# A change to a kernel

A Trainium2 kernel in Tile. Each change is traced through the code before it is run; then its result is given, and at the end why.

## The inputs

From the reference program:

~~~python
kernel_name = 'mk_xattn_seq_d4_seqx_r4_43d468'
~~~

The reference program's inputs, by name, type and shape:

~~~text
x: float32 [32, 112, 256]
ctx_1024: float32 [32, 375, 256]
L0_xattn_wq: float32 [1024, 256]
L0_xattn_wk: float32 [256, 256]
L0_xattn_wv: float32 [256, 256]
L0_xattn_wo: float32 [256, 1024]
L0_xattn_gq: float32 [256]
L0_xattn_gkv: float32 [256]
L1_xattn_ln1_g: float32 [256]
L1_xattn_ln1_b: float32 [256]
L1_xattn_ln2_g: float32 [256]
L1_xattn_ln2_b: float32 [256]
L1_xattn_ln3_g: float32 [256]
L1_xattn_ln3_b: float32 [256]
L1_xattn_a1_wq: float32 [256, 256]
L1_xattn_a1_wk: float32 [256, 256]
L1_xattn_a1_wv: float32 [256, 256]
L1_xattn_a1_wo: float32 [256, 256]
L1_xattn_a1_bo: float32 [256]
L1_xattn_a2_wq: float32 [256, 256]
L1_xattn_a2_wk: float32 [256, 256]
L1_xattn_a2_wv: float32 [256, 256]
L1_xattn_a2_wo: float32 [256, 256]
L1_xattn_a2_bo: float32 [256]
L1_xattn_ff_w1: float32 [256, 2048]
L1_xattn_ff_b1: float32 [2048]
L1_xattn_ff_w2: float32 [1024, 256]
L1_xattn_ff_b2: float32 [256]
L1_xattn_d_q1: float32 [1]
L1_xattn_d_k1: float32 [1]
L1_xattn_d_v1: float32 [1]
L1_xattn_d_w1: float32 [1]
L1_xattn_d_q2: float32 [1]
L1_xattn_d_k2: float32 [1]
L1_xattn_d_v2: float32 [1]
L1_xattn_d_w2: float32 [1]
L2_xattn_ln1_w: float32 [256]
L2_xattn_ln1_b: float32 [256]
L2_xattn_ln2_w: float32 [256]
L2_xattn_ln2_b: float32 [256]
L2_xattn_Wq: float32 [16, 64, 256]
L2_xattn_Wk: float32 [16, 64, 256]
L2_xattn_Wv: float32 [16, 64, 256]
L2_xattn_Wproj: float32 [256, 1024]
L2_xattn_bproj: float32 [256]
L2_xattn_W1: float32 [1024, 256]
L2_xattn_b1: float32 [1024]
L2_xattn_W2: float32 [256, 1024]
L2_xattn_b2: float32 [256]
L3_xattn_mq_w: float32 [16, 256, 16]
L3_xattn_mq_b: float32 [16, 16]
L3_xattn_mk_w: float32 [16, 256, 16]
L3_xattn_mk_b: float32 [16, 16]
L3_xattn_mv_w: float32 [16, 256, 16]
L3_xattn_mv_b: float32 [16, 16]
L3_xattn_m_proj_w: float32 [256, 256]
L3_xattn_m_proj_b: float32 [256]
L3_xattn_cq_w: float32 [16, 256, 16]
L3_xattn_cq_b: float32 [16, 16]
L3_xattn_ck_w: float32 [16, 256, 16]
L3_xattn_ck_b: float32 [16, 16]
L3_xattn_cv_w: float32 [16, 256, 16]
L3_xattn_cv_b: float32 [16, 16]
L3_xattn_c_proj_w: float32 [256, 256]
L3_xattn_c_proj_b: float32 [256]
L3_xattn_f_w1: float32 [256, 1024]
L3_xattn_f_b1: float32 [1024]
L3_xattn_f_w2: float32 [1024, 256]
L3_xattn_f_b2: float32 [256]
L3_xattn_ln1_g: float32 [256]
L3_xattn_ln1_b: float32 [256]
L3_xattn_ln2_g: float32 [256]
L3_xattn_ln2_b: float32 [256]
L3_xattn_ln3_g: float32 [256]
L3_xattn_ln3_b: float32 [256]
~~~

## The kernel

This version passes the check below. Parts that the changes do not touch are left out, as marked.

~~~python
from contextlib import ExitStack
import concourse.bass as bass
import concourse.tile as tile
from concourse import mybir
from concourse.masks import make_identity
from concourse._compat import with_exitstack
F32 = mybir.dt.float32
F32R = mybir.dt.float32r
BF16 = mybir.dt.bfloat16
AF = mybir.ActivationFunctionType
ALU = mybir.AluOpType
AX = mybir.AxisListType
PSUM = bass.MemoryType.PSUM
DRAM = bass.MemoryType.DRAM
S = 112
T = 375
TE = 376
TB = 125
D = 256
EPS = 1e-5
MAGIC = 12582912.0
NEG = -1.0e30
SWEEPS = ["l0x", "l1s", "l1x", "l1f", "l2x", "l2f", "l3s", "l3x", "l3f"]
PAIRS = [("l0x", "l1s"), ("l1x", "l1f"), ("l2x",), ("l2f", "l3s"), ("l3x", "l3f")]
SPAN = dict(l0x=26, l1s=8, l1x=14, l1f=8, l2x=38, l2f=6, l3s=11, l3x=20, l3f=6)
GB = 2
class Slot:
    def __init__(self, a, r=None, b=None, c=None):
        self.st = [a, r, b, c, None]
class Unit:
    def __init__(self):
        self.atoms, self.slots = [], []
        self.needs = ()
class Weights(dict):
    def __missing__(self, key):
        while key not in self:
            self.step()
        return self[key]
def mm_cost(n, m, passes):
    return passes * max(n, 2 * m) / 2.4
class Kern:
    BUFS = dict(w=8, x=11, xh=4, ki=4, s1=9, sm=32, ot=7, qt=3, pp2=3, k3=11, h=3, qs=2, k6=5)
    PBUFS = dict(sc=3, ps1=4, acc=1)
    LAGS = dict(
# ... lines 45 to 54 left out
    LEAD = dict(
# ... lines 56 to 65 left out
    EARLY = 4
    HORIZON = dict(l0x=8, l1s=8, l1x=11, l1f=11, l2x=16, l2f=1, l3s=19, l3x=14, l3f=9)
    PARTS = dict(l0x=3, l1s=3, l1x=3, l1f=6, l2x=3, l2f=3, l3s=2, l3x=1, l3f=4)
    SCTAG = dict(l1x=("ps1", "sc"), l3x=("sc", "sc"))
    TWICE = ()
    SHARE = {
# ... lines 72 to 89 left out
    SHARES = dict(
# ... lines 91 to 95 left out
    def __init__(self, ctx, tc, A, out, B, sweeps):
# ... lines 97 to 99 left out
        self.cp = ctx.enter_context(tc.tile_pool(name="cp", bufs=1))
        self.wp = ctx.enter_context(tc.tile_pool(name="wp", bufs=1))
        self.sp = ctx.enter_context(tc.tile_pool(name="sp", bufs=1))
        self.pp = ctx.enter_context(tc.tile_pool(name="pp", bufs=1, space=PSUM))
        self.dp = ctx.enter_context(tc.tile_pool(name="dp", bufs=1, space=DRAM))
# ... lines 105 to 107 left out
        c = lambda name, shape, dt: self.cp.tile(shape, dt, name=name, tag=name)
# ... lines 109 to 135 left out
    def t(self, shape, dt, tag, bufs=None):
        self.uid += 1
        return self.sp.tile(shape, dt, tag=tag, name=f"{tag}_{self.uid}", bufs=bufs or self.BUFS[tag])
    def ps(self, shape, tag="ps1", dt=F32):
        self.uid += 1
        return self.pp.tile(shape, dt, tag=tag, name=f"{tag}_{self.uid}", bufs=self.PBUFS[tag])
    def dram(self, shape, dt, tag, bufs):
        self.uid += 1
        return self.dp.tile(shape, dt, tag=tag, name=f"{tag}_{self.uid}", bufs=bufs)
    def turn(self, kind, pool=True):
        w = self.SHARE.get((self.cur, kind), self.SHARES[kind])
        t = self.turns.setdefault((self.cur, kind), [0.0] * 3)
        for e in range(3):
            t[e] += w[e]
        e = t.index(max(t))
        t[e] -= sum(w)
        return e
    def eng(self, kind):
        return (None, self.nc.vector, self.nc.gpsimd)[self.turn(kind)]
    def copy(self, kind, out, in_):
        e = self.turn(kind)
        if e == 0:
            self.nc.scalar.activation(out, in_, AF.Identity)
        elif e == 1:
            self.nc.vector.tensor_copy(out, in_)
        else:
            self.nc.gpsimd.tensor_copy(out, in_)
    def scale(self, kind, out, in_, by, plus=None):
        e = self.turn(kind)
        if e == 0:
            kw = {} if plus is None else dict(bias=self.magic[: in_.shape[0]] if plus is MAGIC else plus)
            self.nc.scalar.activation(out, in_, AF.Identity, scale=by, **kw)
        elif plus is not None:
            (self.nc.vector if e == 1 else self.nc.gpsimd).tensor_scalar(out, in_, by, plus, ALU.mult, ALU.add)
        elif e == 1:
            self.nc.vector.tensor_scalar(out, in_, by, None, ALU.mult)
        else:
            self.nc.gpsimd.tensor_scalar(out, in_, by, 1.0, ALU.mult, ALU.mult)
    def shift(self, kind, out, in_, by, func=AF.Identity):
        if self.turn(kind) == 0:
            self.nc.scalar.activation(out, in_, func, bias=by)
        elif func == AF.Relu:
            self.nc.vector.tensor_scalar(out, in_, by, 0.0, ALU.add, ALU.max)
        else:
            self.nc.vector.tensor_scalar(out, in_, by, None, ALU.add)
    def split(self, src, hi, lo, kinds=("split", "rest")):
        self.copy(kinds[0], hi, src)
        self.eng(kinds[1]).tensor_tensor(lo, src, hi.bitcast(F32), ALU.subtract)
    def mm3(self, out, lhs, rhs, start, stop):
        mm = self.nc.tensor.matmul
        mm(out, lhs(0), rhs(0), start=start, stop=False)
        mm(out, lhs(0), rhs(1), start=False, stop=False)
        mm(out, lhs(1), rhs(0), start=False, stop=stop)
    PARITY = ["L3_xattn_" + p + n for p in "mc" for n in ("wq", "wk", "q_b", "k_b")]
    def vec(self, name, ncol):
        t = self.t([128, ncol], F32, "vec_" + name, 1)
        if name in self.PARITY:
            a = self.A[name].rearrange("(m j d) -> j d m", j=2, d=16)
            for j in range(2):
                self.nc.sync.dma_start(t[:, j : j + 1], a[j].unsqueeze(2))
            return t
        self.nc.sync.dma_start(t, self.A[name].rearrange("(c p) -> p c", p=128))
        return t
    BIAS = dict(
# ... lines 200 to 202 left out
    def load_biases(self):
# ... lines 204 to 210 left out
        nc.gpsimd.memset(raw, 0.0)
        for n, name in enumerate(self.BIAS.values()):
            nc.sync.dma_start(raw[2 * n : 2 * n + 2], self.A[name].partition_broadcast(2))
        self.split(raw, hi, lo)
        nc.vector.tensor_scalar(raw, hi.bitcast(F32), self.parity[:, 0:1], None, ALU.mult)
        nc.vector.scalar_tensor_tensor(self.biases, lo, self.parity[:, 1:2], raw, ALU.mult, ALU.add)
    def bias_mm(self, s, out):
        n = list(self.BIAS).index(s)
        outs = [out] if len(out.shape) == 2 else [out[:, e, :] for e in range(out.shape[1])]
        for e, o in enumerate(outs):
            self.nc.tensor.matmul(o, self.pick[:, n : n + 1].to_broadcast([128, S]), self.biases, start=e == 0, stop=False)
    def scalar(self, name):
        t = self.t([128, 1], F32, "s_" + name, 1)
        self.nc.sync.dma_start(t, self.A[name].partition_broadcast(128))
        return t
    def wtile(self, r, *parts):
# ... lines 227 to 229 left out
        for pi, (key, src, k0, kc, n0, n, *by) in enumerate(parts):
            by = by[0] if by else 1.0
            for q, m in [(q, m) for q in range(kc) for m in range(0, n, 256)]:
                def load(first=pi == 0 and q == 0 and m == 0, o=o, kc=kc, src=src, k=k0 + q, m=m, n0=n0, n=n):
                    if first:
                        self.uid += 1
                        box["w"] = self.wp.tile([128, 2048], F32R, tag="w", name=f"w_{self.uid}", bufs=self.BUFS["w"])
                    v = box["w"][:, o : o + kc * n * 2].rearrange("p (k h n) -> p k h n", k=kc, h=2)
                    a = self.A[src].rearrange("(k p) n -> p k n", p=128)
                    raw = self.t([128, 256], F32, "xh")
                    self.nc.sync.dma_start(raw, a[:, k, n0 + m : n0 + m + 256])
                    return v, raw
                def cut(v, raw, q=q, m=m, src=src, key=key, done=q == kc - 1 and m + 256 >= n, by=by):
                    if by != 1.0:
                        self.nc.vector.tensor_scalar(raw, raw, by, None, ALU.mult)
                    hi, lo = v[:, q, 0, m : m + 256], v[:, q, 1, m : m + 256]
                    if src in self.PARITY:
                        raw = raw.rearrange("p (m j d) -> p j d m", j=2, d=16)
                        hi, lo = (z.rearrange("p (j d m) -> p j d m", j=2, d=16) for z in (hi, lo))
                    self.split(raw, hi, lo)
                    if done:
                        r[key] = v
# ... lines 252 to 254 left out
    def rtile(self, r, key, src, kc, n0, n):
        def load():
            self.uid += 1
            v = self.wp.tile([128, kc, n], F32, tag="w", name=f"w_{self.uid}", bufs=self.BUFS["w"])
            self.nc.sync.dma_start(v, self.A[src].rearrange("(k p) n -> p k n", p=128)[:, :, n0 : n0 + n])
            return (v,)
        def cut(v):
            r[key] = v
        return [(load, cut)]
# ... lines 264 to 294 left out
    def have_x(self, s, b):
        i = self.sweeps.index(s)
        return i == 0 or (i - 1, b) in self.xd
    def beside(self, i):
        return any(self.sweeps[i : i + 2] == list(p) for p in PAIRS) and self.sweeps[i] not in self.AGAIN
    AGAIN = ("l1x", "l1f")
    def load_x(self, s, b):
        i = self.sweeps.index(s)
        if i and self.beside(i - 1):
            return self.xd[i - 1, b]
        x = self.t([S, D], F32, "x")
        self.nc.sync.dma_start(x, self.A["x"][b] if i == 0 else self.xd[i - 1, b])
        return x
    def store_x(self, s, b, x):
        i = self.sweeps.index(s)
        if i == len(self.sweeps) - 1:
            self.nc.sync.dma_start(self.out[b], x)
        elif self.beside(i):
            self.xd[i, b] = x
        else:
            d = self.dram([S, D], F32, f"xd{b}", 2)
            self.nc.sync.dma_start(d, x)
            self.xd[i, b] = d
    def rstd(self, ve, n, p=S):
        r = self.t([128, n], F32, "sm")
        self.nc.gpsimd.tensor_tensor(r[:p], ve, self.nhalf[:p, :n], ALU.pow)
        return r
    def square(self, out, x, p):
        nc = self.nc
        if self.turn("sq") == 0:
            sq = self.t([p, D], F32, "xh")
            nc.scalar.activation(sq, x, AF.Square, scale=1.0 / 16.0, accum_out=out)
            return
        st = self.t([p, 6], F32, "sm")
        mv = self.t([p, 2], F32, "sm")
        nc.vector.bn_stats(st, x)
        nc.vector.bn_aggr(mv, st)
        nc.vector.scalar_tensor_tensor(out, mv[:, 0:1], mv[:, 0:1], mv[:, 1:2], ALU.mult, ALU.add)
# ... lines 333 to 345 left out
    def norm_apply(self, xs, mv, r, g, bias, rms, raw=False):
        nc, gb = self.nc, len(xs)
        W = gb * S
# ... lines 349 to 374 left out
    def norm_atoms(self, s, b0, gb, st, g, bias, rms=False, raw=False):
        L = self.LEAD[s]
        def load():
            st["x"] = [self.load_x(s, b0 + i) for i in range(gb)]
        def stats():
            st["mv"], st["r"] = self.norm_stats(st["x"], rms)
        def apply():
            st["h"] = self.norm_apply(st["x"], st["mv"], st["r"], g, bias, rms, raw)
        return [(L["load"], 0, load), (L["stats"], 0, stats), (L["apply"], gb * 200, apply)]
    def kept(self, b):
        return self.cd.get(b)
    def early_v(self, qd):
        return qd < self.EARLY and "l1x" in self.sweeps and "l2x" in self.sweeps
    def early_kv(self):
        return "l3s" in self.sweeps and "l3x" in self.sweeps
    def values_atoms(self, s, b, wd, st):
        L = self.LEAD[s]
        r = []
        for qd in [qd for qd in range(4) if self.early_v(qd)]:
            z = {}
            def part(a0, na, qd=qd, z=z):
                if a0 == 0:
                    z["v"] = self.t([TB, 3, 256], F32, "k3")
                w = wd["v2", qd // 2]
                self.v64(lambda k, i: w[:, k, i, (qd % 2) * 256 : (qd % 2) * 256 + 256], st["c"], z["v"], a0, na)
                if a0:
                    d = self.vd[b, qd] = self.dram([TB, 3, 256], F32, f"vd{b}_{qd}", 1)
                    self.nc.sync.dma_start(d, z["v"])
            r.append((L["v2"][qd], mm_cost(256, TB, 12), lambda part=part: part(0, 2)))
            r.append((L["v2"][qd], mm_cost(256, TB, 6), lambda part=part: part(2, 1)))
        return r
    def kv_atoms(self, s, b, wd, kb):
        nc = self.nc
        L = self.LEAD[s]
        st = {}
        def load():
            st["c"] = o = self.t([128, 2, 2, TE], F32R, "k6")
            nc.sync.dma_start(o.bitcast(F32), self.kept(b).bitcast(F32))
        def keep_v(v):
            d = self.v3[b] = self.dram([2, TB, 768], F32, f"v3_{b}", 1)
            for q in range(2):
                nc.sync.dma_start(d[q], v[q].rearrange("p a h d -> p (a h d)"))
        blocks = [(a * TB, TB) for a in range(3)]
        return (
            [(L["c2"], 0, load)]
            + self.qk_atoms(L["k2"], lambda: wd["k2"], lambda: lambda k, q: st["c"][:, k, q, :], TE, False, False, kb, None, f"k3_{b}", lambda d: self.k3.update({b: d}))
            + self.v_atoms(L["v2"], lambda: wd["v2"], lambda k, q, a: st["c"][:, k, q, a * TB : (a + 1) * TB], blocks, None, None, keep_v)
        )
    def ctx_atoms(self, s, b, c):
        nc = self.nc
        L = self.LEAD[s]
        def load():
            if self.kept(b) is not None:
                return
            c["raw"] = raw = self.t([128, 2, TE], F32, "k3")
            nc.gpsimd.memset(raw[:, :, T:TE], 0.0)
            nc.sync.dma_start(raw[:, :, :T], self.A["ctxT"][b].rearrange("(k p) t -> p k t", p=128))
        def cut():
            c["c"] = o = self.t([128, 2, 2, TE], F32R, "k6")
            d = self.kept(b)
            if d is not None:
                nc.sync.dma_start(o.bitcast(F32), d.bitcast(F32))
                return
            self.split(c["raw"], o[:, :, 0, :], o[:, :, 1, :], ("ctx", "crest"))
            if s != self.sweeps[-1]:
                d = self.dram([128, 2, 2, TE], F32R, f"cd{b}", 1)
                nc.sync.dma_start(d.bitcast(F32), o.bitcast(F32))
                self.cd[b] = d
        return [(L["cload"], 0, load), (L["cut"], 0, cut)]
    def ctx_norm_atoms(self, s, b, g, c):
        nc = self.nc
        L = self.LEAD[s]
        def load():
            c["cf"] = cf = self.t([TB, 3, D], F32, "k3")
            nc.sync.dma_start(cf, self.A["ctx"][b].rearrange("(a p) d -> p a d", p=TB))
        def stats():
            cf = c["cf"]
            ms = self.t([128, 3], F32, "sm")
            for a in range(3):
                self.square(ms[:TB, a : a + 1], cf[:, a, :], TB)
            ve = self.t([128, 3], F32, "sm")
            nc.vector.tensor_scalar(ve[:TB], ms[:TB], EPS, None, ALU.add)
            c["r"] = self.rstd(ve[:TB], 3, TB)
        def apply():
            cf, r = c["cf"], c["r"]
            for a in range(3):
                self.scale("xn", cf[:, a, :], cf[:, a, :], r[:TB, a : a + 1])
        def trans():
            cf = c["cf"]
            c["c"] = o = self.t([128, 2, 2, TE], F32R, "k6")
            nc.gpsimd.memset(o[:, :, :, T:TE].bitcast(F32), 0.0)
            for k in range(2):
                pst = self.ps([128, 512])
                for a in range(3):
                    nc.tensor.transpose(pst[:, a * TB : (a + 1) * TB], cf[:, a, k * 128 : (k + 1) * 128], self.ident[:TB, :TB])
                self.scale("raw", o[:, k, 0, :T], pst[:, :T], g[:, k : k + 1])
                nc.vector.scalar_tensor_tensor(
                    o[:, k, 1, :T], pst[:, :T], g[:, k : k + 1], o[:, k, 0, :T].bitcast(F32), ALU.mult, ALU.subtract
                )
# ... lines 474 to 513 left out
    def times(self, sm, h, dw):
        sd = self.t([S, h], F32, "sm")
        self.scale("times", sd, sm, dw[:S])
        return sd
    def recip(self, sm, h):
        rs = self.t([S, h], F32, "sm")
        self.nc.vector.reciprocal(rs, sm)
        return rs
    def normalise(self, p, rs, h, n):
        for j in range(h):
            self.scale("prob", p[:, j, :n], p[:, j, :n], rs[:, j : j + 1])
    def quant_p(self, p, rs, out):
        for j in range(p.shape[1]):
            self.scale("round", p[:, j, :], p[:, j, :], rs[:, j : j + 1], MAGIC)
        self.nc.vector.tensor_scalar(out, p, MAGIC + 255.0, -MAGIC, ALU.min, ALU.add)
    def transpose_p(self, p, pt):
        for j in range(2):
            pst = self.ps([128, 3 * S])
            for a in range(3):
                self.nc.tensor.transpose(pst[:TB, a * S : (a + 1) * S], p[:, j, a * TB : (a + 1) * TB], self.ident[:S, :S])
            self.copy("copy", pt[:, j, :], pst[:TB])
# ... lines 535 to 548 left out
    def k64(self, w, c, m):
        nc = self.nc
        ks = self.t([128, 2, TE], F32R, "k3")
        pk = self.ps([128, 512])
        for k in range(2):
            self.mm3(pk[:, :TE], lambda i: w(k, i, m), lambda i: c[:, k, i, :], k == 0, k == 1)
        for j in range(2):
            r = slice(64 * j, 64 * j + 64)
            o = slice(64 * (1 - j), 64 * (1 - j) + 64)
            self.copy("khi", ks[r, j, :], pk[r, :TE])
            nc.vector.tensor_tensor(ks[o, j, :], pk[r, :TE], ks[r, j, :].bitcast(F32), ALU.subtract)
        return ks
    def v64(self, w, c, v, a0, na):
        pv = self.ps([128, 2, 256])
        for a in range(na):
            for k in range(2):
                self.mm3(
                    pv[:TB, a, :], lambda i: c[:, k, i, (a0 + a) * TB : (a0 + a + 1) * TB], lambda i: w(k, i), k == 0, k == 1
                )
        self.copy("vcopy", v[:, a0 : a0 + na, :], pv[:TB, :na, :])
    def cross64(self, s, wd, gvec, bvec, gqa, gkv=None):
        nc, B, gb = self.nc, self.B, GB
        W = gb * S
# ... lines 572 to 586 left out
    def unit64(self, s, b0, i, qd, gb, W, g, cx, wd, wq, wk, wv, gqa, gkv, gvec, bvec):
        nc = self.nc
        L = self.LEAD[s]
        u = Unit()
        st = {}
        bs = slice(i * S, (i + 1) * S)
        first = qd == 0
# ... lines 594 to 601 left out
        def vproj(a0, na):
            if a0 == 0:
                kv["v"] = self.t([TB, 3, 256], F32, "k3")
            self.v64(wv, cx["c"], kv["v"], a0, na)
        def vload():
            kv["v"] = self.t([TB, 3, 256], F32, "k3")
            nc.sync.dma_start(kv["v"], self.vd[b0 + i, qd])
# ... lines 609 to 616 left out
        def mk(m):
            z = {}
            def a():
                qs = g["q", qd]
                scs = []
                for j in range(2):
                    sc = self.ps([S, 512], "sc")
                    scs.append(sc)
                    hd = 2 * m + j
                    kk = kv["k", qd // 2][:, qd % 2, :] if gqa else kv["k", m][:, j, :]
                    for q in range(2):
                        nc.tensor.matmul(sc[:, :TE], qs[:, hd, q, bs], kk, start=q == 0, stop=q == 1)
                z["p"], z["sm"] = self.softmax(scs, T)
            def b():
                if not gqa:
                    st["pt", m] = self.t([TB, 2, 3 * S], F32, "k3")
                elif m == 0:
                    pt = self.t([TB, 2, 2, 3 * S], F32, "k6")
                    st["pt"], st["pt", 0], st["pt", 1] = pt, pt[:, 0], pt[:, 1]
                self.transpose_p(z["p"], st["pt", m])
            def c():
                if m == 0:
                    return
                vq = kv["v"]
                av = self.ps([128, 2, S])
                for mm in range(1 if gqa else 2):
                    for a in range(3):
                        ta = slice(a * S, (a + 1) * S)
                        for j in range(2):
                            hd = qd if gqa else 2 * mm + j
                            o = av[64 * j : 64 * j + 64]
                            nc.tensor.matmul(
                                o if gqa else o[:, mm, :],
                                vq[:, a, hd * 64 : hd * 64 + 64],
                                st["pt"][:, :, j, ta] if gqa else st["pt", mm][:, j, ta],
                                start=a == 0,
                                stop=a == 2,
                            )
                ot = st["ot"] = self.t([128, 2, 2, S], F32R, "ot")
                self.copy("ohi", ot[:, 0], av)
                nc.vector.tensor_tensor(ot[:, 1], av, ot[:, 0].bitcast(F32), ALU.subtract)
            return Slot(a, lambda: self.normalise(z["p"], self.recip(z["sm"], 2), 2, T), b, c)
        u.slots = [mk(0), mk(1)]
        def proj():
            if qd == 0 and i == 0:
                g["acc"] = self.ps([S, gb, D], "acc")
                if s in self.BIAS:
                    self.bias_mm(s, g["acc"])
            for c in range(2):
                ch = 2 * qd + c
                wo = wd["o", ch // 4]
                self.mm3(
                    g["acc"][:, i, :], lambda q: st["ot"][:, q, c, :], lambda q: wo[:, ch % 4, q, :],
                    ch == 0 and i == 0 and s not in self.BIAS, ch == 7 and i == gb - 1,
                )
            if qd == 3 and i == gb - 1:
                self.residual(s, b0, g)
        u.slots[-1].st[4] = proj
        return u
    def residual(self, s, b0, g):
        for e, x in enumerate(g["xr" if s in self.AGAIN else "x"]):
            self.nc.vector.tensor_tensor(x, g["acc"][:, e, :], x, ALU.add)
            self.store_x(s, b0 + e, x)
    def keys_out(self, hl, W, tag, bufs):
        d = self.dram([2, 2, 16, 8, W], F32R, tag, bufs)
        for j in range(2):
            self.nc.sync.dma_start(d[:, j].rearrange("q d m n -> (d m) q n").bitcast(F32), hl[j].bitcast(F32))
        return d
    def keys_in(self, d, W):
        n = 4
        ts = [self.t([128, n, W], F32R, "k6") for _ in range(8 // n)]
        src = d.rearrange("q j d m n -> (q j d) m n")
        for ti, t in enumerate(ts):
            for u in range(2):
                self.nc.sync.dma_start(t[64 * u : 64 * u + 64].bitcast(F32), src[:, ti * n : (ti + 1) * n, :].bitcast(F32))
        return lambda m: ts[m // n][:, m % n, :]
# ... lines 693 to 706 left out
    def queries_in(self, d, i):
        t = self.t([128, 2, 8, S], F32R, "qs")
        for j in range(2):
            for q in range(2):
                src = d[i, j, q].rearrange("j d m n -> (j d) (m n)").bitcast(F32)
                for u in range(2):
                    o = 64 * q + 32 * u
                    self.nc.sync.dma_start(t[o : o + 32, j].rearrange("p m n -> p (m n)").bitcast(F32), src)
        return lambda hd: t[:, hd % 2, hd // 2, :]
    def fkq(self, ps, inv, shape):
        nc = self.nc
        p = shape[0]
        f = self.t(shape, F32, "qt")
        self.scale("fk", f, ps, inv[:p], MAGIC)
        self.eng("clip").tensor_scalar(f, f, MAGIC + 127.0, MAGIC - 128.0, ALU.min, ALU.max)
        return f
    def qk_atoms(self, lead, w, src, W, isq, quant, prm, put, tag=None, keep=None):
        nc = self.nc
        z = {}
        def half(c):
            if quant and c == 0:
                z["i"] = self.t([128, 2, 2, W] if isq else [128, 2, W], BF16, "ot" if isq else "ki")
            pq = self.ps([128, W])
# ... lines 730 to 744 left out
        def fin():
# ... lines 746 to 755 left out
            elif isq:
                i = z["i"]
                put(lambda hd: i[32 * (hd % 8 // 2) : 32 * (hd % 8 // 2) + 32, hd // 8, hd % 2, :])
            else:
                i = z["i"]
                put(lambda hd: i[32 * (hd % 8 // 2) : 32 * (hd % 8 // 2) + 32, hd // 8, :])
        cost = mm_cost(W, 128, 6)
        return [(lead, cost, lambda: half(0)), (lead, cost, lambda: half(1)), (lead, 0, fin)]
    def v_atoms(self, lead, w, lhs, blocks, inv, put, keep=None):
        nc = self.nc
        z = {}
        nb = len(blocks)
        R = blocks[0][1]
        def part(a0, na):
            if a0 == 0:
                if inv is not None:
                    t = self.t([R, nb, 2, 8, 32], BF16, "k3" if nb > 1 else "s1")
                    z["v"] = [t[:, :, q] for q in range(2)]
                else:
                    z["v"] = [self.t([R, nb, 8, 32], F32, "k3" if nb > 1 else "s1") for _ in range(2)]
                for q, t in enumerate(z["v"]):
                    nc.gpsimd.memset(t[:, :, :, 16 * (1 - q) : 16 * (1 - q) + 16], 0.0)
            pv = self.ps([128, 2, 256])
            for a in range(na):
                r = blocks[a0 + a][1]
                for k in range(2):
                    self.mm3(pv[:r, a, :], lambda i: lhs(k, i, a0 + a), lambda i: w()[:, k, i, :], k == 0, k == 1)
            r = blocks[a0][1]
            for q in range(2):
                o = z["v"][q][:r, a0 : a0 + na, :, 16 * q : 16 * q + 16]
# ... lines 786 to 791 left out
        def fin():
            if keep:
                keep(z["v"])
            else:
                put(self.v_of(z["v"], blocks))
        cost = mm_cost(256, R, 6)
        r = [(lead, cost * min(2, nb), lambda: part(0, min(2, nb)))]
        if nb > 2:
            r.append((lead, cost, lambda: part(2, 1)))
        return r + [(lead, 0, fin)]
    def v_of(self, v, blocks):
        return lambda a, hd: v[(hd // 4) % 2][: blocks[a][1], a, 4 * (hd // 8) + hd % 4, :]
    def attn16(self, s, wd, gvec, bvec, quant, self_attn, qb=None, kb=None, vb=None, dl=None):
        B, gb = self.B, GB
        units = []
        for b0 in range(0, B, gb):
            g = {}
            for i in range(gb):
                units.append(self.unit16(s, b0, i, gb, g, wd, quant, self_attn, qb, kb, vb, dl, gvec, bvec))
        return units
    def unit16(self, s, b0, i, gb, g, wd, quant, self_attn, qb, kb, vb, dl, gvec, bvec):
        nc = self.nc
        W = gb * S
        bs = slice(i * S, (i + 1) * S)
        L = self.LEAD[s]
        u = Unit()
        st = {}
        both = int(quant and self_attn)
        hs = lambda: g["h"]
        if self_attn:
            blocks = [(0, S)]
            lhs = lambda k, q, a: g["h"](k, q)[:, bs]
        else:
            blocks = [(0, 128), (128, 128), (256, T - 256)] if quant else [(a * TB, TB) for a in range(3)]
            lhs = lambda k, q, a: st["c"][:, k, q, blocks[a][0] : blocks[a][0] + blocks[a][1]]
            if quant or not self.early_kv():
                u.atoms += self.ctx_atoms(s, b0 + i, st)
        nb = len(blocks)
        if i == 0:
            u.needs = [b0 + e for e in range(gb)]
            u.atoms += self.norm_atoms(s, b0, gb, g, gvec, bvec)
        wk, wq, wv = (lambda key: lambda: wd[key])("k"), (lambda key: lambda: wd[key])("q"), (lambda key: lambda: wd[key])("v")
        if not self_attn and not quant and self.early_kv():
            b = b0 + i
            def kload():
                st["k"] = self.keys_in(self.k3[b], TE)
            def vload():
                v = [self.t([TB, 3, 8, 32], F32, "k3") for _ in range(2)]
                for q in range(2):
                    nc.sync.dma_start(v[q].rearrange("p a h d -> p (a h d)"), self.v3[b][q])
                st["v"] = self.v_of(v, blocks)
            u.atoms += [(L["kload"], 0, kload), (L["vload"], 0, vload)]
        elif not self_attn:
            cs = lambda: lambda k, q: st["c"][:, k, q, :]
            u.atoms += self.qk_atoms(L["k"], wk, cs, TE, False, quant, dl["ik"] if quant else kb, lambda f: st.update(k=f))
        if i == 0:
            u.atoms += self.qk_atoms(L["q"], wq, hs, W, True, quant, dl["iq"] if quant else qb, lambda f: g.update(q=f))
            if self_attn:
                u.atoms += self.qk_atoms(L["k"], wk, hs, W, False, quant, dl["ik"] if quant else kb, lambda f: g.update(k=f))
        if not quant:
            u.atoms.append((L["qload"], 0, lambda: st.update(q=self.queries_in(g["q"], i))))
        if self_attn or quant or not self.early_kv():
            u.atoms += self.v_atoms(L["v"], wv, lhs, blocks, dl["iv"] if quant else None, lambda f: st.update(v=f))
        if s == "l1x":
            u.atoms += self.values_atoms(s, b0 + i, wd, st)
        if s == "l3s" and self.early_kv():
            u.atoms += self.kv_atoms(s, b0 + i, wd, self.kb)
        def av(heads, pt, first, octets):
            if first:
                st["av"] = self.ps([128, 2, S])
            o = st["av"]
            for a in range(nb):
                for n, hd in enumerate(heads):
                    r = hd % 4
                    oc = hd // 8 if both else 0
                    odd = hd // 4 % 2
                    nc.tensor.matmul(
                        o[32 * r : 32 * r + 32, oc, :],
                        st["v"](a, hd),
                        pt(a, n),
                        start=a == 0 and odd == 0 and oc == 0,
                        stop=a == nb - 1 and odd == 1 and oc == both,
                        tile_position=(0, 32 * r),
                    )
            if octets:
                if octets[0] == 0:
                    st["ot"] = self.t([128, 2, 2, S], F32R, "ot")
                oc = slice(octets[0], octets[-1] + 1)
                hi, lo = st["ot"][:, 0, oc, :], st["ot"][:, 1, oc, :]
                o = o[:, : len(octets), :]
                if quant:
                    self.scale("ohi", hi, o, dl["so"])
                    nc.vector.scalar_tensor_tensor(lo, o, dl["so"], hi.bitcast(F32), ALU.mult, ALU.subtract)
                else:
                    bi = vb[:, octets[0] : octets[0] + 1]
                    self.shift("ohi", hi, o, bi)
                    nc.vector.scalar_tensor_tensor(lo, o, bi, hi.bitcast(F32), ALU.add, ALU.subtract)
        def pair(pr):
            z = {}
            qd, m = pr // 2, pr % 2
            def a():
                scs = []
                for j in range(2):
                    sc = self.ps([S, 512], self.SCTAG[s][j])
                    scs.append(sc)
                    if quant:
                        q, k = g["q"](2 * pr + j)[:, bs], st["k"](2 * pr + j)
                    else:
                        q, k = st["q"](2 * pr + j), st["k"](pr)
                    self.mark[s] = nc.tensor.matmul(sc[:, :TE], q, k, start=True, stop=True)
                z["p"], z["sm"] = self.softmax(scs, T, dl["sc"][:S] if quant else None)
                if quant:
                    z["sm"] = self.times(z["sm"], 2, dl["dw"])
            def r():
                if not quant:
                    self.normalise(z["p"], self.recip(z["sm"], 2), 2, T)
                    return
                if m == 0:
                    st["pq", qd] = pq = self.t([S, 4, 384], BF16, "k3")
                    nc.gpsimd.memset(pq[:, :, T:], 0.0)
                pq = st["pq", qd]
                self.quant_p(z["p"][:, :, :T], self.recip(z["sm"], 2), pq[:, 2 * m : 2 * m + 2, :T])
            def b():
                if quant:
                    if m == 1:
                        st["pt", qd] = pt = self.t([128, 12, S], BF16, "k3")
                        nc.sync.dma_start_transpose(pt, st["pq", qd].rearrange("p h t -> p (h t)"))
                    return
                st["pt", qd, m] = self.t([TB, 2, 3 * S], F32, "k3")
                self.transpose_p(z["p"], st["pt", qd, m])
            def c():
                if m == 0 or qd % 2 == 0 and s in self.TWICE:
                    return
                for qq in (qd - 1, qd) if s in self.TWICE else (qd,):
                    heads, ocs = range(4 * qq, 4 * qq + 4), [qq // 2] if qq % 2 else []
                    if quant:
                        with self.tc.issue_after(self.mark[s].ins):
                            av(heads, lambda a, r: st["pt", qq][: blocks[a][1], 3 * r + a, :], qq % 2 == 0, ocs)
                    else:
                        av(heads, lambda a, r: st["pt", qq, r // 2][:, r % 2, a * S : (a + 1) * S], qq % 2 == 0, ocs)
            return Slot(a, r, b, c)
        def quad(qd):
            z = {}
            heads = [2 * qd, 2 * qd + 1, 8 + 2 * qd, 9 + 2 * qd] if quant else [8 * (qd // 2) + qd % 2 + 2 * i for i in range(4)]
            def a():
                sc = self.ps([S, 4, S], "sc")
                if not quant:
                    nc.tensor.matmul(sc, self.identb[:S, :S], self.mask.unsqueeze(1).to_broadcast([S, 4, S]), start=True, stop=False)
                for j, hd in enumerate(heads):
                    if quant:
                        q, k = g["q"](hd)[:, bs], g["k"](hd)[:, bs]
                    else:
                        q, k = st["q"](hd), g["k"](hd // 2)[:, bs]
                    self.mark[s] = nc.tensor.matmul(sc[:, j, :], q, k, start=quant, stop=quant or j == 3)
                z["p"], z["sm"] = self.softmax4(sc, dl["sc"][:S] if quant else None)
                if quant:
                    z["sm"] = self.times(z["sm"], 4, dl["dw"])
            def r():
                p, rs = z["p"], self.recip(z["sm"], 4)
                if not quant:
                    self.eng("prob4").tensor_tensor(p, p, rs.unsqueeze(2).to_broadcast([S, 4, S]), ALU.mult)
                    return
                z["pq"] = pq = self.t([S, 4, 128], BF16, "s1")
                nc.gpsimd.memset(pq[:, :, S:], 0.0)
                self.quant_p(p, rs, pq[:, :, :S])
            def b():
                if quant:
                    z["pt"] = pt = self.t([128, 4, S], BF16, "s1")
                    nc.sync.dma_start_transpose(pt, z["pq"].rearrange("p h t -> p (h t)"))
                    return
                pst = self.ps([128, 4, S])
                for j in range(4):
                    nc.tensor.transpose(pst[:S, j, :], z["p"][:, j, :], self.ident[:S, :S])
                z["pt"] = self.t([S, 4, S], F32, "pp2")
                self.copy("copy", z["pt"], pst[:S])
            def c():
                pt = z["pt"]
                if quant:
                    with self.tc.issue_after(self.mark[s].ins):
                        av(heads, lambda a, n: pt[:S, n, :], qd == 0, [0, 1] if qd == 3 else [])
                    return
                st["pt", qd] = pt
                if qd % 2 == 0 and s in self.TWICE:
                    return
                for qq in (qd - 1, qd) if s in self.TWICE else (qd,):
                    av([8 * (qq // 2) + qq % 2 + 2 * i for i in range(4)], lambda a, n: st["pt", qq][:S, n, :], qq % 2 == 0, [qq // 2] if qq % 2 else [])
            return Slot(a, r, b, c)
        u.slots = [quad(qd) for qd in range(4)] if self_attn else [pair(pr) for pr in range(8)]
        def fin():
            x = st["xr"] if s in self.AGAIN else g["x"][i]
            po = self.ps([S, D])
            wo = wd["o"]
            self.bias_mm(s, po)
            for c in range(2):
                self.mm3(po, lambda q: st["ot"][:, q, c, :], lambda q: wo[:, c, q, :], False, c == 1)
            nc.vector.tensor_tensor(x, po, x, ALU.add)
            self.store_x(s, b0 + i, x)
        u.slots[-1].st[4] = fin
        if s in self.AGAIN:
            u.atoms.append((L["again"], 0, lambda: st.update(xr=self.load_x(s, b0 + i))))
        return u
    def ff(self, s, wd, gvec, bvec, b1, glu):
        return [self.unitff(s, b0, GB, wd, gvec, bvec, b1, glu) for b0 in range(0, self.B, GB)]
    def unitff(self, s, b0, gb, wd, gvec, bvec, b1, glu):
        nc = self.nc
        W = gb * S
        L = self.LEAD[s]
        u = Unit()
        u.needs = [b0 + e for e in range(gb)]
        g = {}
        u.atoms += self.norm_atoms(s, b0, gb, g, gvec, bvec, raw=glu)
        def up(ch):
            pf = self.ps([128, W])
            if glu:
                w = wd["1", ch // 8]
                for k in range(2):
                    nc.tensor.matmul(pf, w[:, k, (ch % 8) * 128 : (ch % 8) * 128 + 128], g["h"][:, k, :], start=k == 0, stop=k == 1)
                return pf
            w = wd["1", ch // 4]
            for k in range(2):
                self.mm3(pf, lambda i: w[:, k, i, (ch % 4) * 128 : (ch % 4) * 128 + 128], lambda i: g["h"](k, i), k == 0, k == 1)
            return pf
        def gate(c):
            if c == 0:
                g["g"] = self.t([128, 8, W], F32, "qs")
            pf = up(c + 8)
            self.shift("gate", g["g"][:, c, :], pf, b1[:, c + 8 : c + 9])
# ... lines 1019 to 1022 left out
        def mk(c):
# ... lines 1024 to 1037 left out
            def b():
                w = wd["2"] if glu else wd["2", c // 4]
                for i in range(gb):
                    if glu:
                        nc.tensor.matmul(
                            g["acc"][:, i, :], z["uu"][:, i * S : (i + 1) * S], w[:, c, :],
                            start=False, stop=c == 7 and i == gb - 1,
                        )
                        continue
                    self.mm3(
                        g["acc"][:, i, :], lambda q: z["ul"][:, q, i * S : (i + 1) * S], lambda q: w[:, c % 4, q, :],
                        False, c == 7 and i == gb - 1,
                    )
                if c == 7:
# ... lines 1052 to 1070 left out
    def sweep_units(self, s, wd):
        n = f"L{s[1]}_xattn_"
        if s == "l0x":
            return self.cross64(s, wd, self.vec(n + "gq", 2), None, True, self.vec(n + "gkv", 2))
        if s == "l2x":
            return self.cross64(s, wd, self.vec(n + "ln1_w", 2), self.vec(n + "ln1_b", 2), False)
        if s in ("l1s", "l1x"):
            q = "1" if s == "l1s" else "2"
            return self.attn16(
                s, wd, self.vec(f"{n}ln{q}_g", 2), self.vec(f"{n}ln{q}_b", 2), True, q == "1", dl=self.deltas(q)
            )
        if s in ("l3s", "l3x"):
            q, p = ("1", "m") if s == "l3s" else ("2", "c")
            if s == "l3s" and self.early_kv():
                self.kb = self.vec(n + "ck_b", 2)
            qb = self.vec(f"{n}{p}q_b", 2)
            self.nc.vector.tensor_scalar(qb, qb, 0.25, None, ALU.mult)
            return self.attn16(
                s, wd, self.vec(f"{n}ln{q}_g", 2), self.vec(f"{n}ln{q}_b", 2), False, q == "1",
                qb=qb, kb=None if s == "l3x" and self.early_kv() else self.vec(f"{n}{p}k_b", 2), vb=self.vec(f"{n}{p}v_b", 2),
            )
        b = {"l1f": ("ln3_g", "ln3_b", "ff_b1"), "l2f": ("ln2_w", "ln2_b", "b1"), "l3f": ("ln3_g", "ln3_b", "f_b1")}[s]
# ... lines 1093 to 1095 left out
    def order(self, units):
# ... lines 1097 to 1100 left out
        for p in [p for p in pairs if p]:
# ... lines 1102 to 1105 left out
            last = len(p)
            for q, s in enumerate(p):
                n = sum(len(u.slots) for u in units[s])
                off = max(GB * dur + self.DELAY[s] * dur, done + self.GAP - t0) if q else 0.0
                k = 0
                for ui, u in enumerate(units[s]):
                    for sl in u.slots:
                        ev.append((t0 + off + dur * self.B * k / n, self.sweeps.index(s), ui, k, s, sl))
# ... lines 1114 to 1118 left out
    DELAY = dict(l1s=3, l1f=5, l3s=3, l3f=3)
    GAP = 30.0
    PAUSE = 4
    OVER = dict(l2x=0.0, l3x=34.0)
    def run(self):
# ... lines 1124 to 1129 left out
        begin, end = {}, {}
        for k, (s, ui, _) in enumerate(slots):
            if s is None:
                continue
            begin.setdefault((s, ui), k)
            end[s, ui] = k
        first = {s: begin[s, 0] for s in self.sweeps}
        mine = {s: [k for k, e in enumerate(slots) if e[0] == s] for s in self.sweeps}
        due = {}
        for s in self.sweeps:
            for n, k in enumerate(mine[s]):
                for q in range(1, 5):
                    m = n + self.LAGS[s][q]
# ... lines 1143 to 1146 left out
        after = {s: max(j for j in due if any(slots[k][0] == s for _, k in due[j])) + 1 for s in self.sweeps}
        atoms = {}
        for s in self.sweeps:
            n, at = 0, []
            for u in units[s]:
                for q, (lead, cost, f) in enumerate(u.atoms):
                    m = n - lead
                    d = mine[s][m] if 0 <= m < len(mine[s]) else mine[s][0] + m if m < 0 else mine[s][-1] + m - len(mine[s]) + 1
                    at.append((d, m, len(at), cost, f, u.needs if cost == 0 and lead == self.LEAD[s]["load"] else ()))
                n += len(u.slots)
            atoms[s] = sorted(at, key=lambda e: e[:3])
        wq = {s: [(k == 0,) + c for tl in ws[s][0] for k, c in enumerate(tl)] for s in self.sweeps}
        free_at = {}
        for s in self.sweeps:
            n, last = len(ws[s][0]), len(units[s]) - 1
            def free(k, m):
                free_at[k] = free_at.get(k, 0) + m
                return m
# ... lines 1165 to 1170 left out
            elif s in ("l0x", "l1s"):
                n -= free(begin[s, last] + 1, 3 if s == "l0x" else 1)
            elif not (s == "l3x" and self.early_kv()):
                n -= free(begin[s, last] + 1, 1)
            free(after[s], n)
        free_w = self.BUFS["w"]
        held = []
        def cut_w():
            while held:
                f, st = held.pop(0)
                f(*st)
        def load_w(s):
            nonlocal free_w
            new, ld, ct = wq[s].pop(0)
            free_w -= new
            assert free_w >= 0, s
            held.append((ct, ld()))
        for s in self.sweeps:
            def step(s=s):
                cut_w()
                for _ in range(2):
                    if wq[s]:
                        load_w(s)
                cut_w()
            ws[s][1].step = step
        budget = 0.0
        def settle(k, s):
            at = atoms[s]
            while at and at[0][3] == 0 and at[0][0] <= k and all(self.have_x(s, b) for b in at[0][5]):
                self.cur = s
                at.pop(0)[4]()
        def ahead(k):
            r = []
            for s in self.sweeps:
                for d, _, _, cost, _, needs in atoms[s]:
                    if d > k + self.HORIZON[s] or cost == 0 and (d > k or needs):
                        break
                    r.append((d, cost, s))
            return sorted(r, key=lambda e: e[0])
        def fill(k, share):
            nonlocal budget
            budget += share
            while budget > 0:
                q = [e for e in ahead(k) if e[1]]
                if not q:
                    break
# ... lines 1217 to 1259 left out
@with_exitstack
def tile_kernel(ctx: ExitStack, tc: tile.TileContext, A, out, B=32, sweeps=SWEEPS):
    Kern(ctx, tc, A, out, B, list(sweeps)).run()
def layout(inputs):
    import numpy as np
    I = {k: np.asarray(v) for k, v in inputs.items()}
    r = {"x": I["x"], "ctx": I["ctx_1024"], "ctxT": I["ctx_1024"].transpose(0, 2, 1)}
    def rows16(w):
        return w.reshape((2, 2, 4, 16) + w.shape[1:]).transpose([0, 2, 1, 3] + list(range(4, w.ndim + 3))).reshape(w.shape)
    def cols16(w):
        return w.reshape(256, 2, 2, 4, 16).transpose(0, 2, 1, 3, 4).reshape(256, 256)
# ... lines 1271 to 1305 left out
def kernel(**inputs):
# ... lines 1307 to 1313 left out
    for name, a in layout(inputs).items():
        arrays[f"in_{name}_dram"] = a
        A[name] = nc.dram_tensor(f"in_{name}_dram", a.shape, _mybir.dt.from_np(a.dtype), kind="ExternalInput").ap()
    out = nc.dram_tensor("out_0_dram", (32, S, D), _mybir.dt.from_np(_np.dtype("float32")), kind="ExternalOutput").ap()
# ... lines 1318 to 1322 left out
~~~

## The check

Each version is built for the chip and then run in the instruction-level simulator with its race detector on. The run must end, and the outputs must be finite and agree with the reference within bounds. A version can fail by a data race, a semaphore race, a deadlock, NaN or inf, wrong values, a read of memory that it has not written, or a refusal by the build. The simulator fills memory that was never written with NaN and refuses most reads of bytes that still belong to an earlier tile. Tile gives a tile its slot at its first write; tiles of one tag take their slots in the order in which the code first writes them, while other ready work may be reordered; a deadlock over slots is found when the kernel is built.

## Change 1, to the kernel above

~~~diff
--- before.py
+++ after.py
@@ -1,4 +1,4 @@
-from contextlib import ExitStack
+from contextlib import ExitStack, nullcontext
 import concourse.bass as bass
 import concourse.tile as tile
 from concourse import mybir
@@ -856,23 +856,27 @@
             u.atoms += self.values_atoms(s, b0 + i, wd, st)
         if s == "l3s" and self.early_kv():
             u.atoms += self.kv_atoms(s, b0 + i, wd, self.kb)
-        def av(heads, pt, first, octets):
+        def av(heads, pt, first, octets, ahead=True):
             if first:
                 st["av"] = self.ps([128, 2, S])
             o = st["av"]
-            for a in range(nb):
-                for n, hd in enumerate(heads):
-                    r = hd % 4
-                    oc = hd // 8 if both else 0
-                    odd = hd // 4 % 2
-                    nc.tensor.matmul(
-                        o[32 * r : 32 * r + 32, oc, :],
-                        st["v"](a, hd),
-                        pt(a, n),
-                        start=a == 0 and odd == 0 and oc == 0,
-                        stop=a == nb - 1 and odd == 1 and oc == both,
-                        tile_position=(0, 32 * r),
-                    )
+            turn = list(enumerate(heads))
+            if ahead and nb > 1:
+                turn = turn[2:] + turn[:2]
+            with self.tc.high_priority(offset=400) if ahead else nullcontext():
+                for a in range(nb):
+                    for n, hd in turn:
+                        r = hd % 4
+                        oc = hd // 8 if both else 0
+                        odd = hd // 4 % 2
+                        nc.tensor.matmul(
+                            o[32 * r : 32 * r + 32, oc, :],
+                            st["v"](a, hd),
+                            pt(a, n),
+                            start=a == 0 and odd == 0 and oc == 0,
+                            stop=a == nb - 1 and odd == 1 and oc == both,
+                            tile_position=(0, 32 * r),
+                        )
             if octets:
                 if octets[0] == 0:
                     st["ot"] = self.t([128, 2, 2, S], F32R, "ot")
@@ -926,7 +930,7 @@
                     heads, ocs = range(4 * qq, 4 * qq + 4), [qq // 2] if qq % 2 else []
                     if quant:
                         with self.tc.issue_after(self.mark[s].ins):
-                            av(heads, lambda a, r: st["pt", qq][: blocks[a][1], 3 * r + a, :], qq % 2 == 0, ocs)
+                            av(heads, lambda a, r: st["pt", qq][: blocks[a][1], 3 * r + a, :], qq % 2 == 0, ocs, False)
                     else:
                         av(heads, lambda a, r: st["pt", qq, r // 2][:, r % 2, a * S : (a + 1) * S], qq % 2 == 0, ocs)
             return Slot(a, r, b, c)
@@ -968,7 +972,7 @@
                 pt = z["pt"]
                 if quant:
                     with self.tc.issue_after(self.mark[s].ins):
-                        av(heads, lambda a, n: pt[:S, n, :], qd == 0, [0, 1] if qd == 3 else [])
+                        av(heads, lambda a, n: pt[:S, n, :], qd == 0, [0, 1] if qd == 3 else [], False)
                     return
                 st["pt", qd] = pt
                 if qd % 2 == 0 and s in self.TWICE:
~~~

### Trace

1. Hunks in order.
   - Import: `nullcontext` is added.
   - `av` gains `ahead=True`; its matmul loop runs over `turn`, which is rotated by two when `ahead and nb > 1`, under `self.tc.high_priority(offset=400)` or `nullcontext()`. It touches the `ps1` tile `st["av"]`, reads `st["v"]` and `pt`, and changes TensorE order and priority.
   - `pair`, quant branch: `av(..., ocs, False)`.
   - `quad`, quant branch: `av(..., False)`.
   - No tag, shape, buffer count or semaphore is written by hand.

2. Which sweeps change? The quant calls (l1s, l1x) pass `False`. The `turn` list is then plain `list(enumerate(heads))`, the context is `nullcontext()`, and the loops are the old ones. The two non-quant calls keep the default `True`: `quad` in l3s and `pair` in l3x. For l3s, `blocks = [(0, S)]` gives nb = 1, so there is priority but no rotation. For l3x, three blocks of TB give nb = 3, so there is priority and rotation.

3. Does rotation pair a head with another head's probabilities? `turn` holds (n, hd) tuples, and the rotation moves whole tuples. For l3x with qq = 0 it is [(2,2),(3,3),(0,0),(1,1)]. The matmul reads `st["v"](a, hd)` and `pt(a, n)`, which is `st["pt", qq, r // 2][:, r % 2, ...]` with n passed as r. Head 2 reads `st["pt", 0, 1][:, 0]`, as before. For qq = 3 the list is [(2,14),(3,15),(0,12),(1,13)], and n still equals hd % 4. The pairing is closed by `turn = list(enumerate(heads))` standing before the slice.

4. Can the new order let one head's `start` erase another head's partial sum? In l3x the heads of one call are four consecutive numbers, so r takes 2, 3, 0, 1 and the outputs are partitions 64–95, 96–127, 0–31 and 32–63 of `o[:, 0, :]`. The Trainium skill's PSUM page says that `first_mm` clears the bank over the written 32-partition quadrants only. Each quadrant receives its own matmuls in a fixed sequence.
   - qq = 0, a = 0: odd = 0, so `start` is true once in each quadrant.
   - qq = 0, a = 1 and 2: `start` is false, so they add.
   - qq = 1: odd = 1, `start` is never true, so three more products add; `stop` is true at a = 2.
   - qq = 2 allocates a new `st["av"]` and repeats the pattern up to qq = 3.
   
   Per quadrant the order stays a = 0, 1, 2 for the even call, then 0, 1, 2 for the odd call. Rotating among quadrants leaves this alone.

5. Is the same true of l3s, where heads are [0,2,4,6] for qd = 0? There r is 0, 2, 0, 2 and odd is 0, 0, 1, 1: heads 4 and 6 add onto what heads 0 and 2 started. A rotation would put the adding heads first, and the later start would overwrite them. The guard `if ahead and nb > 1` keeps l3s unrotated, since nb = 1. For qd = 1, heads [1,3,5,7] start quadrants 1 and 3 only. The order of start before add is kept.

6. Could priority move an adding matmul in front of its start? Within a call all matmuls get the same offset. Across calls, the odd call writes the same bytes of the same tile as the even call; Tile tracks RAW, WAR and WAW through tile access history, so that pair carries an edge. A priority picks among ready instructions and removes no edge. On TensorE the skill states that MATMULs start and complete in program order, so the emitted order is also the PSUM landing order.

7. Could a hoisted matmul read `st["pt", ...]` or `st["v"]` too early? The writers are `transpose_p` through `self.copy("copy", pt[:, j, :], pst[:TB])` and the DMAs of `vload`, all on Tile tiles. These are RAW edges across engines and become semaphore waits. The first matmul now needs `st["pt", qq, 1]` rather than `["pt", qq, 0]`. Both keys were read in the same `c()` before, so both `b()` calls precede it in code order.

8. Bank conflicts: while matmuls run early, VectorE and the copy engines read other `ps1` tiles. Two live tiles never share a bank. The evacuation of `st["av"]` by `self.shift("ohi", hi, o, bi)` and `scalar_tensor_tensor` lies outside the priority block and depends on the matmuls. Between TensorE writes the hazard is different row tiles; here `tile_position=(0, 32 * r)` keeps row 0, and only columns differ, which the skill allows in one bank.

9. Can the priority bring about a slot deadlock? The only tile first written inside the block is `st["av"]`, tag `ps1`, with 4 slots. First writes of one tag stay in code order, so the hoisted matmul cannot take a slot ahead of the transpose tiles before it. When `first` is false, no `ps1` tile is allocated. No other tile is created between the matmuls of one call, so rotation moves no reader past another tile's first write. Running earlier brings the release of `pt` tiles (`k3`, `pp2`) forward. Slot order in the left-out parts of `run` is not visible, and the call order there is unaltered.

10. Names and operands: `ahead` inside `av` is a parameter, while the `ahead` function in `run` lives in another scope. `nullcontext` is imported. `self.tc` is already used for `issue_after`. `high_priority(offset=400)` is a scheduler call whose signature no printed line shows; nothing shown contradicts it. Operands, dtypes and shapes of the matmul are unaltered.

11. Left-out lines (`run`, `order`, `softmax`, `fin`, part of `v_atoms`) are not touched by the diff, and no verdict hangs on them.

12. Weighing: no certain fault was found. The riskiest new access is the first rotated matmul into `st["av"]` in l3x, which starts at quadrant 2. It is closed by `o[32 * r : 32 * r + 32, oc, :]` with one quadrant per head, and the order-sensitive l3s case is closed by `nb > 1`. The remaining doubt is how the scheduler treats priority when slots are scarce. The forecast is that this version passes.

Verdict before the run: it passes the check (chance of passing: 83 in 100).

### Result

The version passed the check. It also gave the right result on a Trainium2 chip.

## Why change 1 passed

A near version read memory that it had not written, or went out of bounds:

~~~text
RuntimeError: Attempt to read data for psum tensor ps1_14075_53348 (id: 4629) accessed memory that's potentially conflicting with
  - ps1_14058_53277 (line 141, id: 4624)
~~~

From that version to this one:

~~~diff
--- before.py
+++ after.py
@@ -862,5 +862,5 @@
             o = st["av"]
             turn = list(enumerate(heads))
-            if ahead:
+            if ahead and nb > 1:
                 turn = turn[2:] + turn[:2]
             with self.tc.high_priority(offset=400) if ahead else nullcontext():
~~~

The place most easily broken is l3s, where several heads share an output quadrant. There `heads` for qd = 0 is [0, 2, 4, 6], so `r = hd % 4` gives 0, 2, 0, 2. `odd` is 0, 0, 1, 1: heads 0 and 2 carry `start`, and heads 4 and 6 add onto them. With one block, a rotation by two issues 4, 6, 0, 2, so the fresh `st["av"]` is first met by an accumulating matmul. `if ahead and nb > 1` prevents this, since nb is 1 in l3s.

The near version rotated there as well. Its message reports a read of a `ps1` tile whose bytes potentially conflict with an earlier `ps1` tile; likely that read is head 4's accumulation, though the message names no instruction.

In l3x nb is 3 and the four heads of a call fall in four quadrants, so rotation keeps each quadrant's order: start at a = 0 of the even call, then adds.

The rule comes from the PSUM skill page: where a group uses `first_mm`, its first matmul issued in a bank and quadrant must carry it. By that page the near version on a chip would lose the products of the heads issued first, because the later start overwrites them (not run).

The trace in hindsight. Step 5 decided it: it found the shared quadrants of l3s and the guard `nb > 1`; step 4 covered l3x. The near version shows the guard is needed, though the simulator refused the read before the lost sum that step 5 described could show. Step 7 is false for l3s in "The writers are `transpose_p` through `self.copy("copy", pt[:, j, :], pst[:TB])` and the DMAs of `vload`": there `pt` comes from `self.copy("copy", z["pt"], pst[:S])` and `st["v"]` from `v_atoms`. Its claim that both `b()` calls come first holds: the `c()` of the passing kernel before the change already read both keys. Step 6 is false for l3s in "the odd call writes the same bytes of the same tile as the even call": there the even call writes quadrants 0 and 2 and the odd call quadrants 1 and 3, so the start and the add that share bytes stand in one call. The pass settles the doubts in steps 10 and 12 about the `high_priority` call and slots for this build, and the chip run gave right values.

To carry over. When a change reorders matmuls that accumulate in PSUM, list bank, quadrant and `start` per matmul for every caller, and check that the starting matmul still comes first in each quadrant.
